# A change to a kernel

A Trainium2 kernel in Tile for eight cores. Each change is traced through the code before it is run; then its result is given, and at the end why.

## The inputs

From the reference program:

~~~python
kernel_name = 'mk_xattn_ffn_d1_seqx_r2_5c1a54'
~~~

The reference program's inputs, by name, type and shape, before any split over the cores:

~~~text
x: bfloat16 [2, 1024, 2048]
ctx_4096: bfloat16 [2, 2048, 2048]
L0_xattn_x1_scale: bfloat16 [1]
L0_xattn_x1_zp: bfloat16 [1]
L0_xattn_x2_scale: bfloat16 [1]
L0_xattn_x2_zp: bfloat16 [1]
L0_ffn_w_gate: bfloat16 [1024, 2048]
L0_ffn_s_wgate: bfloat16 [1024]
L0_ffn_w_up: bfloat16 [1024, 2048]
L0_ffn_s_wup: bfloat16 [1024]
L0_ffn_w_down: bfloat16 [2048, 1024]
L0_ffn_s_wdown: bfloat16 [2048]
L0_ffn_inv_gate: bfloat16 [2048]
L0_ffn_inv_up: bfloat16 [2048]
L0_ffn_inv_inter: bfloat16 [1024]
~~~

## The kernel

This version passes the check below.

~~~python
import concourse.bass as bass
import concourse.tile as tile
from concourse import mybir
from concourse.libnrt import (
    PhysicalAddress,
    get_dma_mask_from_physical,
    logical_to_physical_core_id,
)
from concourse.masks import make_identity
F32 = mybir.dt.float32
F16 = mybir.dt.float16
BF16 = mybir.dt.bfloat16
I16 = mybir.dt.int16
ALU = mybir.AluOpType
ACTF = mybir.ActivationFunctionType
GROUPS = [list(range(8))]
EPS = 1e-5
NT = 10
LAG = 4
def input_shard_spec():
    eight = ("core_a", "core_b", "hbm")
    return {
        "x": ("core_a", ("core_b", "hbm"), None),
        "ctx_4096": ("core_a", None, None),
        "L0_ffn_w_gate": (eight, None),
        "L0_ffn_w_up": (eight, None),
        "L0_ffn_w_down": (eight, None),
    }
def kernel(tc, ins, outs):
    nc = tc.nc
    V, A, T, G = nc.vector, nc.scalar, nc.tensor, nc.gpsimd
    out = outs[0]
    x_d = ins["x"].rearrange("b s d -> (b s) d")
    ctx_d = ins["ctx_4096"].rearrange("b s d -> (b s) d")
    wg_d, wu_d, wd_d = ins["L0_ffn_w_gate"], ins["L0_ffn_w_up"], ins["L0_ffn_w_down"]
    out_v = out.rearrange("b s d -> (b s) d").rearrange("(r t p) c -> t p r c", r=8, t=2)
    P = tc.sbuf_pool(name="persist", bufs=1)
    TP = tc.psum_pool(name="tp", bufs=2)
    ACC = tc.psum_pool(name="acc", bufs=6)
    S4 = tc.sbuf_pool(name="s4", bufs=6)
    SM = tc.sbuf_pool(name="small", bufs=4)
    QT = tc.sbuf_pool(name="qt", bufs=4)
    WGU = tc.sbuf_pool(name="wgu", bufs=1)
    with tc.manual_schedule(), P as P, TP as TP, ACC as ACC, S4 as S4, SM as SM, QT as QT, WGU as WGU:
        x2 = [P.tile([128, 2048], F32, name=f"x2_{t}") for t in range(2)]
        x_t = [x2[t][:, 1024:2048].bitcast(BF16) for t in range(2)]
        raw = P.tile([128, 4], BF16, name="rawsc")
        for i, n in enumerate(("x1_scale", "x2_scale", "x1_zp", "x2_zp")):
            A.dma_start(out=raw[:, i:i + 1], in_=ins["L0_xattn_" + n][:].unsqueeze(0).to_broadcast([128, 1]))
        for h in range(2):
            nc.sync.dma_start(out=x_t[0][:, h * 1024:(h + 1) * 1024], in_=x_d[0:128, h * 1024:(h + 1) * 1024])
        nc.sync.dma_start(out=x_t[1], in_=x_d[128:256, :])
        rg = S4.tile([128, 2048], BF16, name="rg", tag="s4")
        nc.sync.dma_start(out=rg[:], in_=wg_d[:, :])
        bc = {}
        for n in ("inv_gate", "inv_up"):
            bc[n] = P.tile([128, 2048], BF16, name="bc_" + n)
            nc.sync.dma_start(out=bc[n][0:1, :], in_=ins["L0_ffn_" + n][:].unsqueeze(0))
        id16 = P.tile([128, 128], F16, name="id16")
        idb = P.tile([128, 128], BF16, name="idb")
        make_identity(nc, idb[:])
        make_identity(nc, id16[:])
        half = P.tile([128, 1], F32, name="half")
        G.memset(half[:], -0.5)
        ones = P.tile([128, 1], F16, name="ones")
        G.memset(ones[:], 1.0)
        for n in ("inv_gate", "inv_up"):
            G.partition_broadcast(bc[n][:], bc[n][0:1, :])
        sc4 = P.tile([128, 4], F32, name="sc4")
        rs = P.tile([128, 2], F32, name="rs")
        nz1 = P.tile([128, 1], F32, name="nz1")
        s12 = P.tile([128, 1], F32, name="s12")
        nsz = P.tile([128, 1], F32, name="nsz")
        V.tensor_copy(sc4[:], raw[:])
        V.reciprocal(rs[:], sc4[:, 0:2])
        V.tensor_scalar(nz1[:], sc4[:, 2:3], -1.0, None, ALU.mult)
        V.tensor_tensor(s12[:], sc4[:, 0:1], sc4[:, 1:2], ALU.mult)
        V.scalar_tensor_tensor(nsz[:], s12[:], -1.0, sc4[:, 3:4], ALU.mult, ALU.mult)
        rs1, rs2 = rs[:, 0:1], rs[:, 1:2]
        z1, z2 = sc4[:, 2:3], sc4[:, 3:4]
        sh_g = [P.tile([128, 8, 128], BF16, name=f"shg{p}") for p in range(2)]
        sh_u = [P.tile([128, 8, 128], BF16, name=f"shu{p}") for p in range(2)]
        sh_d = [P.tile([128, 4, 2, 128], BF16, name=f"shd{p}") for p in range(2)]
        ab = {n: P.tile([128, 2048], BF16, name="ab_" + n) for n in ("inv_gate", "inv_up")}
        def power(ve):
            r = SM.tile([128, 1], F32, name="rstd", tag="rstd")
            G.tensor_tensor(r[:], ve[:], half[:], ALU.pow)
            return r
        def stats_begin():
            return SM.tile([128, 4, 6], F32, name="st", tag="st")
        def stats_chunk(st, src, c):
            V.bn_stats(st[:, c, :], src[:, c * 512:(c + 1) * 512])
        def stats_end(st):
            mv = SM.tile([128, 2], F32, name="mv", tag="mv")
            V.bn_aggr(mv[:], st[:].rearrange("p a b -> p (a b)"))
            ve = SM.tile([128, 1], F32, name="ve", tag="ve")
            V.tensor_scalar(ve[:], mv[:, 1:2], EPS, None, ALU.add)
            return mv, power(ve)
        def transpose8(q, h, ident, dt):
            ps = TP.tile([128, 8, 128], dt, name="tps", tag="tps")
            for j in range(8):
                k = h * 8 + j
                T.transpose(ps[:, j, :], q[:, k * 128:(k + 1) * 128], ident[:])
            return ps
        def ln1_ab(mv, rstd):
            a = SM.tile([128, 1], F32, name="a", tag="a")
            b = SM.tile([128, 1], F32, name="b", tag="b")
            V.tensor_tensor(a[:], rstd[:], rs1, ALU.mult)
            V.scalar_tensor_tensor(b[:], mv[:, 0:1], -1.0, a[:], ALU.mult, ALU.mult)
            V.tensor_tensor(b[:], b[:], z1, ALU.add)
            return a, b
        x1T = [QT.tile([128, 16, 128], F16, name=f"x1T{t}", tag="qt") for t in range(2)]
        q1 = [S4.tile([128, 2048], F16, name=f"q1_{t}", tag="s4") for t in range(2)]
        def hs(h):
            return slice(h * 1024, (h + 1) * 1024)
        st = stats_begin()
        for c in range(4):
            stats_chunk(st, x_t[0], c)
        mv, rstd = stats_end(st)
        a0, b0 = ln1_ab(mv, rstd)
        for h in range(2):
            V.tensor_scalar(q1[0][:, hs(h)].bitcast(I16), x_t[0][:, hs(h)], a0[:, 0:1], b0[:, 0:1], ALU.mult, ALU.add)
            V.tensor_scalar(q1[0][:, hs(h)], q1[0][:, hs(h)].bitcast(I16), 0.0, 255.0, ALU.max, ALU.min)
        def shard(dst, src):
            for p in range(2):
                ps = transpose8(src, p, idb, BF16)
                A.copy(dst[p][:], ps[:])
        shard(sh_g, rg)
        ps = transpose8(q1[0], 0, id16, F16)
        V.tensor_scalar(x1T[0][:, 0:8, :], ps[:], z1, None, ALU.subtract)
        ps = transpose8(q1[0], 1, id16, F16)
        A.activation(x1T[0][:, 8:16, :], ps[:], ACTF.Identity, bias=nz1[:, 0:1])
        gW = [WGU.tile([128, 8, 8, 128], BF16, name=f"gw{p}") for p in range(2)]
        uW = [WGU.tile([128, 8, 8, 128], BF16, name=f"uw{p}") for p in range(2)]
        CP = tc.sbuf_pool(name="ctxp", bufs=1)
        with CP as CP:
            ctxA, ctxB = [None] * 16, [None] * 16
            def load(k, h):
                if h == 0:
                    ct = CP.tile([128, 1024], F16, name="ctxA", tag="ctxA", bufs=9)
                    ctxA[k] = ct
                else:
                    ct = CP.tile([128, 1024], F16, name=f"ctxB{k}")
                    ctxB[k] = ct
                nc.sync.dma_start(out=ct[:].bitcast(BF16), in_=ctx_d[k * 128:(k + 1) * 128, hs(h)])
            def quant(k, h, on_act):
                ct = (ctxA if h == 0 else ctxB)[k]
                r, i = ct[:].bitcast(BF16), ct[:].bitcast(I16)
                if on_act:
                    A.activation(i, r, ACTF.Identity, scale=rs2, bias=z2)
                else:
                    V.tensor_scalar(i, r, rs2, z2, ALU.mult, ALU.add)
                V.tensor_scalar(ct[:], i, 0.0, 255.0, ALU.max, ALU.min)
            acc0 = [ACC.tile([128, 512], F32, name="acc", tag="acc") for _ in range(4)]
            acc1 = [ACC.tile([128, 512], F32, name="acc", tag="acc") for _ in range(2)]
            def xmm(t, k, cs):
                acc = (acc0, acc1)[t]
                for c in cs:
                    src = ctxA[k] if c < 2 else ctxB[k]
                    T.matmul(acc[c][:], x1T[t][:, k, :], src[:, (c % 2) * 512:(c % 2 + 1) * 512],
                             start=k == 0, stop=k == 15)
            sm1 = SM.tile([128, 2], F32, name="sm1", tag="sm1")
            nm1 = SM.tile([128, 1], F32, name="nm1", tag="nm1")
            mv1 = SM.tile([128, 1], F32, name="mv1", tag="mv1")
            ve1 = SM.tile([128, 1], F32, name="ve", tag="ve")
            A.activation(q1[1][:], x_t[1], ACTF.Identity, accum_out=sm1[:, 0:1])
            for k in range(2):
                load(k, 0)
                load(k, 1)
            quant(0, 0, False)
            V.tensor_scalar(nm1[:], sm1[:, 0:1], -1.0 / 2048, None, ALU.mult)
            V.tensor_scalar(mv1[:], sm1[:, 0:1], 1.0 / 2048, None, ALU.mult)
            A.activation(q1[1][:], x_t[1], ACTF.Square, bias=nm1[:, 0:1], accum_out=sm1[:, 1:2])
            quant(0, 1, False)
            V.tensor_scalar(ve1[:], sm1[:, 1:2], 1.0 / 2048, EPS, ALU.mult, ALU.add)
            r1 = power(ve1)
            quant(1, 0, False)
            a1, b1 = ln1_ab(mv1, r1)
            A.activation(q1[1][:].bitcast(I16), x_t[1], ACTF.Identity, scale=a1[:, 0:1], bias=b1[:, 0:1])
            quant(1, 1, False)
            ru = S4.tile([128, 2048], BF16, name="ru", tag="s4")
            rd = [S4.tile([128, 1024], BF16, name=f"rd{i}", tag="s4") for i in range(2)]
            for k in range(NT):
                if k + 2 < NT:
                    load(k + 2, 0)
                    load(k + 2, 1)
                elif k + 2 == NT:
                    for kk in range(NT, 16):
                        load(kk, 0)
                if k >= 2:
                    if k > 2:
                        quant(k, 0, False)
                        quant(k, 1, True)
                    else:
                        quant(k, 0, False)
                        quant(k, 1, False)
                xmm(0, k, range(4))
                if k == 1:
                    V.tensor_scalar(q1[1][:], q1[1][:].bitcast(I16), 0.0, 255.0, ALU.max, ALU.min)
                    for h in range(2):
                        ps = transpose8(q1[1], h, id16, F16)
                        if h == 0:
                            V.tensor_scalar(x1T[1][:, 0:8, :], ps[:], z1, None, ALU.subtract)
                        else:
                            A.activation(x1T[1][:, 8:16, :], ps[:], ACTF.Identity, bias=nz1[:, 0:1])
                if k >= LAG:
                    xmm(1, k - LAG, range(2))
                if k == NT - 3:
                    for n in ("inv_gate", "inv_up"):
                        V.tensor_scalar(ab[n][:].bitcast(I16), bc[n][:].bitcast(I16), 0x7FFF, None, ALU.bitwise_and)
            for k in range(NT, 16):
                load(k, 1)
                quant(k, 0, k % 2 == 1)
                xmm(0, k, (0, 1))
                if (k - NT) % 2:
                    xmm(1, NT - LAG + (k - NT) // 2, range(2))
            nc.sync.dma_start(out=ru[:], in_=wu_d[:, :])
            for i in range(2):
                nc.sync.dma_start(out=rd[i][:], in_=wd_d[i * 128:(i + 1) * 128, :])
            def evac_x2(t, c, acc):
                sl = slice(c * 512, (c + 1) * 512)
                V.scalar_tensor_tensor(x2[t][:, sl], acc[:], s12[:, 0:1], x_t[t][:, sl], ALU.mult, ALU.add)
            st0 = stats_begin()
            mark = SM.tile([1, 2], F16, name="mark", tag="mark")
            for k in range(NT, 16):
                if k == 14:
                    G.tensor_copy(mark[:], ctxB[k][0:1, 0:2])
                quant(k, 1, k % 3 != 1)
                if k in (11, 12):
                    evac_x2(0, k - 11, acc0[k - 11])
                if k in (13, 14):
                    stats_chunk(st0, x2[0], k - 13)
                xmm(0, k, (2, 3))
                if (k - NT) % 2:
                    xmm(1, NT - LAG + 3 + (k - NT) // 2, range(2))
            COL = tc.collective(replica_groups=GROUPS, alternate_barrier_sems=True, shared_outs=[w[:] for w in gW + uW], sems=4)
            with COL as cc:
                incs = []
                def bcast(p, dst, src):
                    incs.append(cc.remote_dma_broadcast_einops(
                        dst[:].rearrange("p r k i -> p r (k i)"), src[:].rearrange("p k i -> p (k i)"),
                        remote_sem=cc.sems[p], repeat="R p c -> S p R c"))
                for p in range(2):
                    bcast(p, gW[p], sh_g[p])
                k0 = NT - LAG + 6
                for k in range(k0, 16):
                    xmm(1, k, range(2))
                shard(sh_u, ru)
                for p in range(2):
                    bcast(2 + p, uW[p], sh_u[p])
                for c in (2, 3):
                    evac_x2(0, c, acc0[c])
                    stats_chunk(st0, x2[0], c)
                    acc1.append(ACC.tile([128, 512], F32, name="acc", tag="acc"))
                for c in (2, 3):
                    for k in range(16):
                        xmm(1, k, (c,))
                for p in range(4):
                    cc.wait_inc(cc.sems[p], incs[p], acquire=[(gW + uW)[p][:]])
            for p in range(2):
                ps = TP.tile([128, 4, 2, 128], BF16, name="tps", tag="tps")
                for j in range(4):
                    for i in range(2):
                        T.transpose(ps[:, j, i, :], rd[i][:, (p * 4 + j) * 128:(p * 4 + j + 1) * 128], idb[:])
                A.copy(sh_d[p][:], ps[:])
            beta = []
            for t in range(2):
                pr = TP.tile([128, 1], F32, name="pr", tag="tps")
                for k in range(16):
                    T.matmul(pr[:], x1T[t][:, k, :], ones[:], start=k == 0, stop=k == 15)
                bt = P.tile([128, 1], F32, name=f"beta{t}")
                A.activation(bt[:], pr[:], ACTF.Copy, scale=nsz[:, 0:1])
                beta.append(bt)
        WS = (("g", "inv_gate"), ("u", "inv_up"))
        def ln2_head(t, st):
            mv, rstd = stats_end(st)
            nb = SM.tile([128, 1], F32, name="nb", tag="b")
            V.scalar_tensor_tensor(nb[:], mv[:, 0:1], -1.0, rstd[:], ALU.mult, ALU.mult)
            xn = S4.tile([128, 2048], BF16, name="xn", tag="s4")
            an = S4.tile([128, 2048], BF16, name="an", tag="s4")
            A.activation(xn[:, hs(1)], x2[t][:, hs(1)], ACTF.Identity, scale=rstd[:, 0:1], bias=nb[:, 0:1])
            V.tensor_scalar(xn[:, hs(0)], x2[t][:, hs(0)], rstd[:, 0:1], nb[:, 0:1], ALU.mult, ALU.add)
            for h in range(2):
                V.tensor_scalar(an[:, hs(h)].bitcast(I16), xn[:, hs(h)].bitcast(I16), 0x7FFF, None, ALU.bitwise_and)
            return xn, an
        def ln2_scale(an, w, inv):
            q = S4.tile([128, 2048], F16, name="q2" + w, tag="s4")
            mx = SM.tile([128, 1], F32, name="mx", tag="mx")
            V.tensor_tensor_reduce(q[:].bitcast(BF16), an[:], ab[inv][:], 1.0, 0.0, ALU.mult, ALU.max, mx[:])
            sc = SM.tile([128, 1], F32, name="sc", tag="sc" + w)
            rq = SM.tile([128, 1], F32, name="rq", tag="rq")
            V.tensor_scalar(sc[:], mx[:], 1.0 / 127.0, 1e-8, ALU.mult, ALU.max)
            V.reciprocal(rq[:], sc[:])
            return q, sc, rq
        def ln2_q(xn, inv, q, rq):
            for h in range(2):
                xs = S4.tile([128, 1024], F32, name="xs", tag="s4")
                G.tensor_tensor(xs[:], xn[:, hs(h)], bc[inv][:, hs(h)], ALU.mult)
                A.activation(q[:, hs(h)].bitcast(I16), xs[:], ACTF.Copy, scale=rq[:, 0:1])
        def ln2_t(q, name):
            qt = QT.tile([128, 16, 128], F16, name=name, tag="qt")
            for h in range(2):
                V.tensor_copy(q[:, hs(h)], q[:, hs(h)].bitcast(I16))
                ps = transpose8(q, h, id16, F16)
                if h == 0:
                    V.tensor_copy(qt[:, 0:8, :], ps[:])
                else:
                    A.copy(qt[:, 8:16, :], ps[:])
            return qt
        DN = tc.sbuf_pool(name="dn", bufs=1)
        S2 = tc.sbuf_pool(name="s2p", bufs=4)
        with DN as DN, S2 as S2:
            dW = [DN.tile([128, 8, 1024], BF16, name=f"dn{p}") for p in range(2)]
            for n, w in (("s_wgate", 1024), ("s_wup", 1024), ("inv_inter", 1024), ("s_wdown", 2048)):
                bc[n] = DN.tile([128, w], BF16, name="bc_" + n)
            def bc_load():
                for n in ("s_wgate", "s_wup", "inv_inter", "s_wdown"):
                    nc.sync.dma_start(out=bc[n][0:1, :], in_=ins["L0_ffn_" + n][:].unsqueeze(0))
                for n in ("s_wgate", "s_wup", "inv_inter", "s_wdown"):
                    G.partition_broadcast(bc[n][:], bc[n][0:1, :])
            def mm_w(accs, qt, W, k, js):
                for j in js:
                    T.matmul(accs[j][:], qt[:, k, :], W[k // 8][:, 4 * j:4 * j + 4, k % 8, :],
                             start=k == 0, stop=k == 15)
            def new_acc(n):
                return [ACC.tile([128, 512], F32, name="acc", tag="acc") for _ in range(n)]
            def js_(j):
                return slice(j * 512, (j + 1) * 512)
            def inter_g(acc, sc):
                r = []
                for j in range(2):
                    g = S2.tile([128, 512], F32, name="g", tag="s2")
                    V.scalar_tensor_tensor(g[:], acc[j][:], sc[:, 0:1], bc["s_wgate"][:, js_(j)], ALU.mult, ALU.mult)
                    A.activation(g[:], g[:], ACTF.Silu)
                    r.append(g)
                return r
            def inter_u(acc, sc, gs):
                it = S4.tile([128, 1024], F32, name="it", tag="s4")
                mx = SM.tile([128, 2], F32, name="mx2", tag="mx2")
                for j in range(2):
                    u = S2.tile([128, 512], F32, name="u", tag="s2")
                    V.scalar_tensor_tensor(u[:], acc[j][:], sc[:, 0:1], bc["s_wup"][:, js_(j)], ALU.mult, ALU.mult)
                    V.tensor_tensor(u[:], gs[j][:], u[:], ALU.mult)
                    ib = S2.tile([128, 512], BF16, name="ib", tag="s1", bufs=1)
                    V.tensor_scalar(ib[:], u[:], 10.0, -10.0, ALU.min, ALU.max)
                    V.tensor_tensor(it[:, js_(j)], ib[:], bc["inv_inter"][:, js_(j)], ALU.mult)
                    V.tensor_reduce(mx[:, j:j + 1], it[:, js_(j)], mybir.AxisListType.X, ALU.max,
                                    apply_absolute_value=True)
                sc = SM.tile([128, 1], F32, name="sci", tag="sci")
                rq = SM.tile([128, 1], F32, name="rq", tag="rq")
                V.tensor_tensor(sc[:], mx[:, 0:1], mx[:, 1:2], ALU.max)
                V.tensor_scalar(sc[:], sc[:], 1.0 / 127.0, 1e-8, ALU.mult, ALU.max)
                V.reciprocal(rq[:], sc[:])
                q = S2.tile([128, 1024], F16, name="qi", tag="qi", bufs=1)
                for j in range(2):
                    A.activation(q[:, js_(j)].bitcast(I16), it[:, js_(j)], ACTF.Copy, scale=rq[:, 0:1])
                return q, sc
            def inter_t(q):
                qt = QT.tile([128, 8, 128], F16, name="qiT", tag="qt")
                for j in range(2):
                    V.tensor_copy(q[:, js_(j)], q[:, js_(j)].bitcast(I16))
                ps = transpose8(q, 0, id16, F16)
                V.tensor_copy(qt[:], ps[:])
                return qt
            xn0, an0 = ln2_head(0, st0)
            qg0, sg0, rqg0 = ln2_scale(an0, "g", "inv_gate")
            ln2_q(xn0, "inv_gate", qg0, rqg0)
            qu0, su0, rqu0 = ln2_scale(an0, "u", "inv_up")
            st1 = stats_begin()
            evac_x2(1, 0, acc1[0])
            stats_chunk(st1, x2[1], 0)
            tg0 = ln2_t(qg0, "tg0")
            ln2_q(xn0, "inv_up", qu0, rqu0)
            evac_x2(1, 1, acc1[1])
            stats_chunk(st1, x2[1], 1)
            acc = new_acc(2)
            for k in range(12):
                mm_w(acc, tg0, gW, k, (0, 1))
            tu0 = ln2_t(qu0, "tu0")
            for k in range(12, 16):
                mm_w(acc, tg0, gW, k, (0, 1))
            for c in (2, 3):
                evac_x2(1, c, acc1[c])
                stats_chunk(st1, x2[1], c)
            bc_load()
            xn1, an1 = ln2_head(1, st1)
            gs0 = inter_g(acc, sg0)
            COL2 = tc.collective(replica_groups=GROUPS, alternate_barrier_sems=True, shared_outs=[d[:] for d in dW], sems=2)
            with COL2 as cc:
                incs = []
                for p in range(2):
                    incs.append(cc.remote_dma_broadcast_einops(
                        dW[p][:], sh_d[p][:].rearrange("p a b c -> p (a b c)"), remote_sem=cc.sems[p],
                        repeat="R p c -> S p R c"))
                for p in range(2):
                    cc.wait_inc(cc.sems[p], incs[p], acquire=[dW[p][:]])
            qg1, sg1, rqg1 = ln2_scale(an1, "g", "inv_gate")
            ln2_q(xn1, "inv_gate", qg1, rqg1)
            qu1, su1, rqu1 = ln2_scale(an1, "u", "inv_up")
            acc = new_acc(2)
            for k in range(8):
                mm_w(acc, tu0, uW, k, (0, 1))
            for j in range(2):
                for k in range(8, 16):
                    mm_w(acc, tu0, uW, k, (j,))
            tg1 = ln2_t(qg1, "tg1")
            ln2_q(xn1, "inv_up", qu1, rqu1)
            qi0, si0 = inter_u(acc, su0, gs0)
            acc = new_acc(2)
            for j in range(2):
                for k in range(16):
                    mm_w(acc, tg1, gW, k, (j,))
                if j == 0:
                    tu1 = ln2_t(qu1, "tu1")
            ti0 = inter_t(qi0)
            gs1 = inter_g(acc, sg1)
            acc = new_acc(2)
            for j in range(2):
                for k in range(16):
                    mm_w(acc, tu1, uW, k, (j,))
            qi1, si1 = inter_u(acc, su1, gs1)
            RC = [[w[:, 4 * i:4 * i + 4].rearrange("p a k c -> p (a k c)").rearrange("p (r c) -> p r c", r=8)
                   for w in ws for i in range(2)] for ws in (gW, uW)]
            def down(t, c, qt, sc, cc):
                a = new_acc(1)[0]
                for k in range(8):
                    v = dW[k // 4][:].rearrange("p r (k h) -> p r k h", k=4)
                    T.matmul(a[:], qt[:, k, :], v[:, 2 * c:2 * c + 2, k % 4, :], start=k == 0, stop=k == 7)
                sl = js_(c)
                tmp = S2.tile([128, 512], F32, name="otmp", tag="s2")
                V.scalar_tensor_tensor(tmp[:], a[:], sc[:, 0:1], bc["s_wdown"][:, sl], ALU.mult, ALU.mult)
                o = S2.tile([128, 512], BF16, name="o", tag="o", bufs=2)
                V.scalar_tensor_tensor(o[:], tmp[:], beta[t][:, 0:1], x2[t][:, sl], ALU.add, ALU.add)
                r = RC[t][c]
                sem = cc.sems[c]
                for arm in tc.SwitchCoreId([mybir.EngineType.Pool]):
                    rank = arm.logical % 8
                    base = arm.logical - rank
                    dst = logical_to_physical_core_id(base, arm.node_id_4, trn_type="TRN2")
                    if rank:
                        pa = PhysicalAddress.from_phys(dst)
                        cc.remote_dma_fused([bass.RemoteDMATransfer(
                            dma_engine_mask=get_dma_mask_from_physical(arm.pa.phys, dst),
                            srcs=[o[:]],
                            dsts=[bass.Dst(r[:, rank, :], rid=pa.rid, pnc=pa.pnc, write_sem=sem.sem)])])
                    else:
                        if c == 0:
                            cc.wait_entry_barrier(synchronizes=[r])
                        n = 0
                        for q in range(1, 8):
                            src = logical_to_physical_core_id(base + q, arm.node_id_4, trn_type="TRN2")
                            n += bin(get_dma_mask_from_physical(src, dst)).count("1")
                        cc.wait_inc(sem, n, acquire=[r])
                nc.sync.dma_start(out=out_v[t, :, 0, sl], in_=o[:])
                nc.sync.dma_start(out=out_v[t, :, 1:, sl], in_=r[:, 1:, :])
            def out_col(t):
                return tc.collective(replica_groups=GROUPS, alternate_barrier_sems=True, shared_outs=[w[:] for w in (gW, uW)[t]], sems=4)
            with out_col(0) as cc:
                for c in range(4):
                    down(0, c, ti0, si0, cc)
            ti1 = inter_t(qi1)
            with out_col(1) as cc:
                for c in range(4):
                    down(1, c, ti1, si1, cc)
~~~

## The check

Each version is built for the chip and then run in the instruction-level simulator with its race detector on. The run must end, and the outputs must be finite and agree with the reference within bounds. A version can fail by a data race, a semaphore race, a deadlock, NaN or inf, wrong values, a read of memory that it has not written, or a refusal by the build. The simulator fills memory that was never written with NaN and refuses most reads of bytes that still belong to an earlier tile. Tile gives a tile its slot at its first write; tiles of one tag take their slots in the order in which the code first writes them, while other ready work may be reordered; a deadlock over slots is found when the kernel is built.

## Change 1, to the kernel above

~~~diff
--- before.py
+++ after.py
@@ -42,20 +42,27 @@
     QT = tc.sbuf_pool(name="qt", bufs=4)
     WGU = tc.sbuf_pool(name="wgu", bufs=1)
     with tc.manual_schedule(), P as P, TP as TP, ACC as ACC, S4 as S4, SM as SM, QT as QT, WGU as WGU:
+        bc = {}
+        def row(t, n):
+            w = t.shape[-1]
+            G.memset(t[:].bitcast(F32), 0.0)
+            nc.sync.dma_start(out=t[0:128:32, :], in_=ins["L0_ffn_" + n][:].unsqueeze(0).to_broadcast([4, w]))
+        def spread(t):
+            v = t[:].bitcast(F32)
+            V.stream_shuffle(v, v, [0] * 32)
         x2 = [P.tile([128, 2048], F32, name=f"x2_{t}") for t in range(2)]
         x_t = [x2[t][:, 1024:2048].bitcast(BF16) for t in range(2)]
+        for h in range(2):
+            nc.sync.dma_start(out=x_t[0][:, h * 1024:(h + 1) * 1024], in_=x_d[0:128, h * 1024:(h + 1) * 1024])
         raw = P.tile([128, 4], BF16, name="rawsc")
         for i, n in enumerate(("x1_scale", "x2_scale", "x1_zp", "x2_zp")):
-            A.dma_start(out=raw[:, i:i + 1], in_=ins["L0_xattn_" + n][:].unsqueeze(0).to_broadcast([128, 1]))
-        for h in range(2):
-            nc.sync.dma_start(out=x_t[0][:, h * 1024:(h + 1) * 1024], in_=x_d[0:128, h * 1024:(h + 1) * 1024])
+            nc.sync.dma_start(out=raw[:, i:i + 1], in_=ins["L0_xattn_" + n][:].unsqueeze(0).to_broadcast([128, 1]))
         nc.sync.dma_start(out=x_t[1], in_=x_d[128:256, :])
         rg = S4.tile([128, 2048], BF16, name="rg", tag="s4")
         nc.sync.dma_start(out=rg[:], in_=wg_d[:, :])
-        bc = {}
         for n in ("inv_gate", "inv_up"):
             bc[n] = P.tile([128, 2048], BF16, name="bc_" + n)
-            nc.sync.dma_start(out=bc[n][0:1, :], in_=ins["L0_ffn_" + n][:].unsqueeze(0))
+            row(bc[n], n)
         id16 = P.tile([128, 128], F16, name="id16")
         idb = P.tile([128, 128], BF16, name="idb")
         make_identity(nc, idb[:])
@@ -64,18 +71,11 @@
         G.memset(half[:], -0.5)
         ones = P.tile([128, 1], F16, name="ones")
         G.memset(ones[:], 1.0)
-        for n in ("inv_gate", "inv_up"):
-            G.partition_broadcast(bc[n][:], bc[n][0:1, :])
         sc4 = P.tile([128, 4], F32, name="sc4")
         rs = P.tile([128, 2], F32, name="rs")
         nz1 = P.tile([128, 1], F32, name="nz1")
         s12 = P.tile([128, 1], F32, name="s12")
         nsz = P.tile([128, 1], F32, name="nsz")
-        V.tensor_copy(sc4[:], raw[:])
-        V.reciprocal(rs[:], sc4[:, 0:2])
-        V.tensor_scalar(nz1[:], sc4[:, 2:3], -1.0, None, ALU.mult)
-        V.tensor_tensor(s12[:], sc4[:, 0:1], sc4[:, 1:2], ALU.mult)
-        V.scalar_tensor_tensor(nsz[:], s12[:], -1.0, sc4[:, 3:4], ALU.mult, ALU.mult)
         rs1, rs2 = rs[:, 0:1], rs[:, 1:2]
         z1, z2 = sc4[:, 2:3], sc4[:, 3:4]
         sh_g = [P.tile([128, 8, 128], BF16, name=f"shg{p}") for p in range(2)]
@@ -117,10 +117,22 @@
         for c in range(4):
             stats_chunk(st, x_t[0], c)
         mv, rstd = stats_end(st)
+        V.tensor_copy(sc4[:], raw[:])
+        V.reciprocal(rs[:], sc4[:, 0:2])
+        V.tensor_scalar(nz1[:], sc4[:, 2:3], -1.0, None, ALU.mult)
+        V.tensor_tensor(s12[:], sc4[:, 0:1], sc4[:, 1:2], ALU.mult)
+        V.scalar_tensor_tensor(nsz[:], s12[:], -1.0, sc4[:, 3:4], ALU.mult, ALU.mult)
         a0, b0 = ln1_ab(mv, rstd)
         for h in range(2):
             V.tensor_scalar(q1[0][:, hs(h)].bitcast(I16), x_t[0][:, hs(h)], a0[:, 0:1], b0[:, 0:1], ALU.mult, ALU.add)
             V.tensor_scalar(q1[0][:, hs(h)], q1[0][:, hs(h)].bitcast(I16), 0.0, 255.0, ALU.max, ALU.min)
+        sm1 = SM.tile([128, 2], F32, name="sm1", tag="sm1")
+        nm1 = SM.tile([128, 1], F32, name="nm1", tag="nm1")
+        mv1 = SM.tile([128, 1], F32, name="mv1", tag="mv1")
+        ve1 = SM.tile([128, 1], F32, name="ve", tag="ve")
+        A.activation(q1[1][:], x_t[1], ACTF.Identity, accum_out=sm1[:, 0:1])
+        A.activation(nm1[:], sm1[:, 0:1], ACTF.Copy, scale=-1.0 / 2048)
+        A.activation(q1[1][:], x_t[1], ACTF.Square, bias=nm1[:, 0:1], accum_out=sm1[:, 1:2])
         def shard(dst, src):
             for p in range(2):
                 ps = transpose8(src, p, idb, BF16)
@@ -159,27 +171,23 @@
                     src = ctxA[k] if c < 2 else ctxB[k]
                     T.matmul(acc[c][:], x1T[t][:, k, :], src[:, (c % 2) * 512:(c % 2 + 1) * 512],
                              start=k == 0, stop=k == 15)
-            sm1 = SM.tile([128, 2], F32, name="sm1", tag="sm1")
-            nm1 = SM.tile([128, 1], F32, name="nm1", tag="nm1")
-            mv1 = SM.tile([128, 1], F32, name="mv1", tag="mv1")
-            ve1 = SM.tile([128, 1], F32, name="ve", tag="ve")
-            A.activation(q1[1][:], x_t[1], ACTF.Identity, accum_out=sm1[:, 0:1])
             for k in range(2):
                 load(k, 0)
                 load(k, 1)
-            quant(0, 0, False)
-            V.tensor_scalar(nm1[:], sm1[:, 0:1], -1.0 / 2048, None, ALU.mult)
-            V.tensor_scalar(mv1[:], sm1[:, 0:1], 1.0 / 2048, None, ALU.mult)
-            A.activation(q1[1][:], x_t[1], ACTF.Square, bias=nm1[:, 0:1], accum_out=sm1[:, 1:2])
-            quant(0, 1, False)
+            V.tensor_scalar(mv1[:], nm1[:], -1.0, None, ALU.mult)
             V.tensor_scalar(ve1[:], sm1[:, 1:2], 1.0 / 2048, EPS, ALU.mult, ALU.add)
             r1 = power(ve1)
-            quant(1, 0, False)
+            quant(0, 0, False)
+            quant(0, 1, False)
             a1, b1 = ln1_ab(mv1, r1)
             A.activation(q1[1][:].bitcast(I16), x_t[1], ACTF.Identity, scale=a1[:, 0:1], bias=b1[:, 0:1])
+            quant(1, 0, False)
             quant(1, 1, False)
             ru = S4.tile([128, 2048], BF16, name="ru", tag="s4")
             rd = [S4.tile([128, 1024], BF16, name=f"rd{i}", tag="s4") for i in range(2)]
+            COL = tc.collective(replica_groups=GROUPS, alternate_barrier_sems=True,
+                                shared_outs=[w[:] for w in gW + uW], sems=4)
+            cc = COL.__enter__()
             for k in range(NT):
                 if k + 2 < NT:
                     load(k + 2, 0)
@@ -205,6 +213,8 @@
                             A.activation(x1T[1][:, 8:16, :], ps[:], ACTF.Identity, bias=nz1[:, 0:1])
                 if k >= LAG:
                     xmm(1, k - LAG, range(2))
+                if k in (NT - 4, NT - 3):
+                    spread(bc[("inv_gate", "inv_up")[k - NT + 4]])
                 if k == NT - 3:
                     for n in ("inv_gate", "inv_up"):
                         V.tensor_scalar(ab[n][:].bitcast(I16), bc[n][:].bitcast(I16), 0x7FFF, None, ALU.bitwise_and)
@@ -233,30 +243,29 @@
                 xmm(0, k, (2, 3))
                 if (k - NT) % 2:
                     xmm(1, NT - LAG + 3 + (k - NT) // 2, range(2))
-            COL = tc.collective(replica_groups=GROUPS, alternate_barrier_sems=True, shared_outs=[w[:] for w in gW + uW], sems=4)
-            with COL as cc:
-                incs = []
-                def bcast(p, dst, src):
-                    incs.append(cc.remote_dma_broadcast_einops(
-                        dst[:].rearrange("p r k i -> p r (k i)"), src[:].rearrange("p k i -> p (k i)"),
-                        remote_sem=cc.sems[p], repeat="R p c -> S p R c"))
-                for p in range(2):
-                    bcast(p, gW[p], sh_g[p])
-                k0 = NT - LAG + 6
-                for k in range(k0, 16):
-                    xmm(1, k, range(2))
-                shard(sh_u, ru)
-                for p in range(2):
-                    bcast(2 + p, uW[p], sh_u[p])
-                for c in (2, 3):
-                    evac_x2(0, c, acc0[c])
-                    stats_chunk(st0, x2[0], c)
-                    acc1.append(ACC.tile([128, 512], F32, name="acc", tag="acc"))
-                for c in (2, 3):
-                    for k in range(16):
-                        xmm(1, k, (c,))
-                for p in range(4):
-                    cc.wait_inc(cc.sems[p], incs[p], acquire=[(gW + uW)[p][:]])
+            incs = []
+            def bcast(p, dst, src):
+                incs.append(cc.remote_dma_broadcast_einops(
+                    dst[:].rearrange("p r k i -> p r (k i)"), src[:].rearrange("p k i -> p (k i)"),
+                    remote_sem=cc.sems[p], repeat="R p c -> S p R c"))
+            for p in range(2):
+                bcast(p, gW[p], sh_g[p])
+            k0 = NT - LAG + 6
+            for k in range(k0, 16):
+                xmm(1, k, range(2))
+            shard(sh_u, ru)
+            for p in range(2):
+                bcast(2 + p, uW[p], sh_u[p])
+            for c in (2, 3):
+                evac_x2(0, c, acc0[c])
+                stats_chunk(st0, x2[0], c)
+                acc1.append(ACC.tile([128, 512], F32, name="acc", tag="acc"))
+            for c in (2, 3):
+                for k in range(16):
+                    xmm(1, k, (c,))
+            for p in range(4):
+                cc.wait_inc(cc.sems[p], incs[p], acquire=[(gW + uW)[p][:]])
+            COL.__exit__(None, None, None)
             for p in range(2):
                 ps = TP.tile([128, 4, 2, 128], BF16, name="tps", tag="tps")
                 for j in range(4):
@@ -315,9 +324,10 @@
                 bc[n] = DN.tile([128, w], BF16, name="bc_" + n)
             def bc_load():
                 for n in ("s_wgate", "s_wup", "inv_inter", "s_wdown"):
-                    nc.sync.dma_start(out=bc[n][0:1, :], in_=ins["L0_ffn_" + n][:].unsqueeze(0))
-                for n in ("s_wgate", "s_wup", "inv_inter", "s_wdown"):
-                    G.partition_broadcast(bc[n][:], bc[n][0:1, :])
+                    row(bc[n], n)
+            def bc_spread(*names):
+                for n in names:
+                    spread(bc[n])
             def mm_w(accs, qt, W, k, js):
                 for j in js:
                     T.matmul(accs[j][:], qt[:, k, :], W[k // 8][:, 4 * j:4 * j + 4, k % 8, :],
@@ -383,8 +393,6 @@
                 evac_x2(1, c, acc1[c])
                 stats_chunk(st1, x2[1], c)
             bc_load()
-            xn1, an1 = ln2_head(1, st1)
-            gs0 = inter_g(acc, sg0)
             COL2 = tc.collective(replica_groups=GROUPS, alternate_barrier_sems=True, shared_outs=[d[:] for d in dW], sems=2)
             with COL2 as cc:
                 incs = []
@@ -394,6 +402,9 @@
                         repeat="R p c -> S p R c"))
                 for p in range(2):
                     cc.wait_inc(cc.sems[p], incs[p], acquire=[dW[p][:]])
+            xn1, an1 = ln2_head(1, st1)
+            bc_spread("s_wgate")
+            gs0 = inter_g(acc, sg0)
             qg1, sg1, rqg1 = ln2_scale(an1, "g", "inv_gate")
             ln2_q(xn1, "inv_gate", qg1, rqg1)
             qu1, su1, rqu1 = ln2_scale(an1, "u", "inv_up")
@@ -403,6 +414,7 @@
             for j in range(2):
                 for k in range(8, 16):
                     mm_w(acc, tu0, uW, k, (j,))
+            bc_spread("s_wup", "inv_inter")
             tg1 = ln2_t(qg1, "tg1")
             ln2_q(xn1, "inv_up", qu1, rqu1)
             qi0, si0 = inter_u(acc, su0, gs0)
@@ -418,6 +430,7 @@
             for j in range(2):
                 for k in range(16):
                     mm_w(acc, tu1, uW, k, (j,))
+            bc_spread("s_wdown")
             qi1, si1 = inter_u(acc, su1, gs1)
             RC = [[w[:, 4 * i:4 * i + 4].rearrange("p a k c -> p (a k c)").rearrange("p (r c) -> p r c", r=8)
                    for w in ws for i in range(2)] for ws in (gW, uW)]
~~~

### Trace

1. The hunks in diff order.
 - Setup: `row` (Pool memset plus a 4-partition DMA) and `spread` (Vector `stream_shuffle` in place) are added. x loads go ahead of `raw`, whose loads move to the sync queue. Both `partition_broadcast` calls on `inv_gate`/`inv_up` go.
 - The `sc4`, `rs`, `nz1`, `s12`, `nsz` chain moves behind `stats_end(st)`.
 - `sm1`, `nm1`, `mv1`, `ve1` and the Identity and Square passes on `q1[1]` move before `shard`. `nm1` is now made on ScalarE and `mv1` is `-nm1`. The `quant` calls are reordered.
 - `COL.__enter__()` moves before the `NT` loop, and `COL.__exit__` stands where the block ended.
 - `spread` is called at k = 6, 7.
 - `bc_load` uses `row`, and `bc_spread` is called in three places. COL2 moves ahead of `ln2_head(1, st1)` and `inter_g(acc, sg0)`.

2. `row`, shapes. For `inv_gate`, `t` is [128, 2048] BF16 and `t[:].bitcast(F32)` is [128, 1024], 4096 bytes per partition either way. The memset covers every byte. `t[0:128:32, :]` names partitions 0, 32, 64, 96, so it is [4, 2048]. The source is `to_broadcast([4, w])` with w = 2048, also [4, 2048]. The three 1024-wide rows give 512 fp32 and [4, 1024]. The partition step sits in dim 0, which is where the Trainium skill's DMA page says the DGE takes the partition from. Its warning concerns later dims that step partitions, and there are none here. The source repeats, which that page permits, and each destination element is named once. There is no cast, because the same tensors already went to BF16 tiles on sync.

3. `row`, order. Can the memset land after the DMA and erase the row? Both write the same tile, Pool first and sync second in program order. The tile framework tracks write-after-write between them and makes the DMA wait. The same tracking makes `spread` wait for the DMA.

4. `spread`, values. The mask `[0] * 32` gives each lane of a 32-partition group the group's lane 0. The loaded lanes are 0, 32, 64, 96, so all 128 partitions get the row. Data never crosses a quadrant. The input and the output start at partition 0 and have one dtype. Is there a read of unwritten bytes on lanes 1..31? The memset wrote them. Does an fp32 view of two BF16 values make a NaN? The exponent comes from the upper BF16, which is a finite scale, so the word is finite. A subnormal word would need a zero or subnormal upper scale, and the inverse and weight scales are not expected to be that. Is in place a hazard? Each element column is read and written back at the same address, with no shift along the free dim. The overlap danger stated for the 2-port modes concerns shifted operands, and the skill gives `STREAM_SHUFFLE` only a 1× program.

5. `spread`, position. At k = 6 the index `k - NT + 4` is 0, so `inv_gate` is spread. At k = 7 it is 1, so `inv_up` is spread. Then, still at k = 7, `if k == NT - 3` computes `ab` from both. `ln2_q` reads `bc[inv]` much later. No reader comes before.

6. Late spreads. `bc_spread("s_wgate")` precedes `inter_g(acc, sg0)`, its first reader. `bc_spread("s_wup", "inv_inter")` precedes `inter_u(acc, su0, gs0)`. `bc_spread("s_wdown")` precedes both `down` loops. Four names are loaded and four are spread.

7. Scalar chain. `rs1`, `rs2`, `z1`, `z2` are access patterns only, so making them before the writes reads nothing. The first readers of the bytes are `ln1_ab(mv, rstd)`, right below the moved chain, then the `nz1` bias and `quant`. `stats_end` reads only `st`, `mv`, `ve`, `EPS` and `half`, which Pool wrote earlier.

8. Statistics of the second tile. `x_t[1]` is loaded on sync before. Identity accumulates the sum S into `sm1[:, 0:1]`. `nm1 = Copy(S * -1/2048)` is -mean. Square with bias -mean sums the squared deviations into column 1. `mv1 = nm1 * -1` is the mean, and `ln1_ab` reads `mv[:, 0:1]` of a [128, 1] tile, in range. Back-to-back ScalarE instructions would read `sm1` and then `nm1` stale without a semaphore. The framework emits same-engine waits for tracked read-after-write, and `accum_out` and `bias` are operands it sees. The `quant` calls write `ctxA`/`ctxB` only, and (0,0), (0,1), (1,0), (1,1) all still run before k = 0 and k = 1 consume them.

9. Slots. Tag `s4`, six slots, first writes: `rg`, `q1_0`, `q1_1`, `ru`, `rd0`, `rd1`. `q1_1` is now written earlier, but still after `q1_0`, so the order holds and all six fit. Tag `ve`: `ve`, `ve1`, and two in `ln2_head`, which is four of four. Tag `a` sees two and tag `b` sees four. `sm1`, `nm1`, `mv1` are one each. In the later part `xn1`, `an1` still come before `qg1`, and the `g` tiles keep their order, so no tag cycle appears.

10. Early COL. Who touches `gW`/`uW` between the new entry and the first `bcast`? Nobody locally: x matmuls read `x1T`, `ctxA`, `ctxB`, and the WGU pool has its own space. Peers may write once this core has entered, and nothing local is overwritten. The first local reader is `mm_w(acc, tg0, gW, ...)`, after all four `wait_inc(... acquire=...)`. Those waits, sems 0..3 with `incs[0..3]`, are unchanged. `cc` is the value of `__enter__`, and exit is called once on the only path, before the CP pool closes.

11. Work now inside COL. Sync loads, a Pool `mark` copy and Vector work are inside. Could the Pool copy block the peers for ever? It waits for the `ctxB[14]` load only, which needs no peer. `ctxB[14]` is read before `quant(14, 1, ...)` writes in place, and that ordering is tracked. `out_col` also issues sync DMAs inside an open collective.

12. COL2 earlier. Its sources `sh_d` are written by `A.copy` before the CP block ends. Its targets `dW` lie in DN, which may reuse ctx bytes. The last ctx readers are `xmm(1, k, (3,))`, issued well before, and `shared_outs` ties the tiles to the entry barrier. The barrier's internals are not printed. Pool may now sit in `wait_inc` before `power` for tile 1. Each core sends both broadcasts first, and neither of them depends on that `power`, so no cycle forms. The barrier sequence stays COL, COL2, out 0, out 1, so the alternation is the same. The first reader of `dW` is `down`.

13. Removed `partition_broadcast`: the only waits that go are those of its own tiles, and `spread` takes its place before every reader. Pool's new memsets touch SBUF only, and the shuffles use no PSUM. SBUF tiles are the same in size and number.

14. Weighing. No certain fault was found. The riskiest new access is the in-place `V.stream_shuffle(v, v, [0] * 32)` over lanes the DMA did not write. `G.memset(t[:].bitcast(F32), 0.0)` closes it. Next is the long-open collective, which the unchanged `wait_inc` lines close. The forecast is a pass, with some doubt left for unseen builder rules.

Verdict before the run: it passes the check (chance of passing: 85 in 100).

### Result

The version passed the check.

## Why change 1 passed

A near version read memory that it had not written, or went out of bounds:

~~~text
concourse.bass_interp.WorkerFailure: Worker process crashed during simulation: 1 (exit code 1), 2 (exit code 1), 3 (exit code 1), 4 (exit code 1), 5 (exit code 1), 6 (exit code 1), 7 (exit code 1), 8 (exit code 1)
Worker 1 raised RuntimeError: Attempt to read data for sbuf tensor bc_inv_gate_129 (id: 10) accessed memory that's partially uninitialized
(The other workers' errors are in this exception's `raised`, and on stderr.)
~~~

From that version to this one:

~~~diff
--- before.py
+++ after.py
@@ -46,4 +46,5 @@
         def row(t, n):
             w = t.shape[-1]
+            G.memset(t[:].bitcast(F32), 0.0)
             nc.sync.dma_start(out=t[0:128:32, :], in_=ins["L0_ffn_" + n][:].unsqueeze(0).to_broadcast([4, w]))
         def spread(t):
~~~

The easiest place to break is the in-place `V.stream_shuffle(v, v, [0] * 32)` in `spread`. The DMA `out=t[0:128:32, :]` fills only partitions 0, 32, 64 and 96. The operand `v` spans all 128, so 124 partitions would be read unwritten. `G.memset(t[:].bitcast(F32), 0.0)` writes every byte of the tile first. Tile's tracking orders the memset before the DMA and the DMA before the shuffle.

The near version differs by that one line and stopped with "sbuf tensor bc_inv_gate_129 ... partially uninitialized". The message names the tensor but not the instruction. The reader is likely the first spread, at k = 6, since `ab` is computed only at k = 7. The rule that decides is the simulator's: it looks at the whole operand read, even though the mask keeps only lane 0 of each 32-lane group. With the memset, each group takes its lane 0, and the DMA put the row there.

The early `COL.__enter__()` holds because the first local readers of `gW` and `uW` come after the `cc.wait_inc(... acquire=...)` declarations, so those reads wait for the counts. The scalar chain and the `sm1`, `nm1`, `mv1` chain still write before they are read.

The trace in hindsight. The forecast was right. Step 4 decided it: it asked about lanes 1..31 and closed the question with the memset.

Step 12 is false in "Pool may now sit in `wait_inc` before `power`". These calls do not pass `block_collective=True`, so `cc.wait_inc` executes nothing and holds no engine. This core's later accesses to `dW` wait, and the first is in `down`. The conclusion of no cycle stands.

Step 12 left the entry barrier's internals open and step 4 assumed nonzero, normal scales. The pass shows only that neither broke this run in the simulator with these inputs; the chip was not run.

To carry over. When a full broadcast is replaced by a DMA into a few partitions plus a full-width shuffle, check that every partition the shuffle's operand names was written first, including lanes whose values the mask discards.
